# A change to a kernel

A Trainium2 kernel in Tile. Each change is traced through the code before it is run; then its result is given, and at the end why.

## The inputs

From the reference program:

~~~python
kernel_name = 'mk_gnn_resnorm_d1_gnn_r8_4a25e2'
_drawn_inputs = setup_inputs
def setup_inputs(seed: int=0):
    np.random.seed(seed)
    _w = jnp.asarray
    def _rec_inputs():
        import jax
        import jax.numpy as jnp
        _gk = jax.random.key(seed)
        x = -0.0005121 + 1.001 * jax.random.normal(jax.random.fold_in(_gk, 1), (12500, 64), jnp.float32)
        src = jax.random.randint(jax.random.fold_in(_gk, 2), (400000,), 0, 12500, jnp.int32)
        dst = jnp.minimum((12500 * jax.random.uniform(jax.random.fold_in(_gk, 3), (400000,)) ** 2.0).astype(jnp.int32), 99999)
        _o = jnp.argsort(dst, stable=True)
        src = src[_o]
        dst = dst[_o]
        edge_attr_64 = -8.16379e-05 + 0.999858 * jax.random.normal(jax.random.fold_in(_gk, 12), (400000, 64), jnp.float32)
        return (x, src, dst, edge_attr_64)
    x, src, dst, edge_attr_64 = _rec_inputs()
    def _L0_gnn_setup():
        import jax, jax.numpy as jnp
        import numpy as np
        N_NODES = 6250
        N_EDGES = 200000
        HID = 64
        key = jax.random.key(seed)
        ks = jax.random.split(key, 8)
        node_feat = jax.random.normal(ks[0], (N_NODES, HID), dtype=jnp.float32)
        edge_feat = jax.random.normal(ks[1], (N_EDGES, HID), dtype=jnp.float32)
        src = jax.random.randint(ks[2], (N_EDGES,), 0, N_NODES, dtype=jnp.int32)
        dst = jax.random.randint(ks[3], (N_EDGES,), 0, N_NODES, dtype=jnp.int32)
        s1 = 1.0 / np.sqrt(HID)
        s2 = 1.0 / np.sqrt(2 * HID)
        W1 = jax.random.uniform(ks[4], (HID, 2 * HID), jnp.float32, -s1, s1)
        b1 = jax.random.uniform(ks[5], (2 * HID,), jnp.float32, -s1, s1)
        W2 = jax.random.uniform(ks[6], (2 * HID, HID), jnp.float32, -s2, s2)
        b2 = jax.random.uniform(ks[7], (HID,), jnp.float32, -s2, s2)
        return {'node_feat': node_feat, 'edge_feat': edge_feat, 'src': src, 'dst': dst, 'W1': W1, 'b1': b1, 'W2': W2, 'b2': b2}
    _L0_gnn_all = _L0_gnn_setup()
    _L0_gnn_in = {k: v for k, v in _L0_gnn_all.items() if k in ('W1', 'b1', 'W2', 'b2')}
    del _L0_gnn_all
    return {'x': x, 'src': src, 'dst': dst, 'edge_attr_64': edge_attr_64, 'L0_gnn_W1': _L0_gnn_in['W1'], 'L0_gnn_b1': _L0_gnn_in['b1'], 'L0_gnn_W2': _L0_gnn_in['W2'], 'L0_gnn_b2': _L0_gnn_in['b2']}
def setup_inputs(seed=0):
    import zlib
    import numpy as np
    out = dict(_drawn_inputs(seed))
    spreads = {}
    factors = {'L0_gnn_b1': 3.143}
    for name, (base, spread) in spreads.items():
        noise = np.random.default_rng([zlib.crc32(name.encode()), seed]).standard_normal(out[name].shape)
        drawn = base * np.exp(spread * noise) if base else spread * noise
        out[name] = jnp.asarray(drawn.astype(out[name].dtype))
    for name, factor in factors.items():
        out[name] = (out[name] * factor).astype(out[name].dtype)
    return out
~~~

## The kernel

This version passes the check below.

~~~python
from contextlib import ExitStack
import concourse.bass as bass
import concourse.tile as tile
from concourse import mybir
from concourse.masks import make_identity
from concourse._compat import with_exitstack
F32 = mybir.dt.float32
I32 = mybir.dt.int32
AF = mybir.ActivationFunctionType
OP = mybir.AluOpType
AX = mybir.AxisListType
PSUM = bass.MemoryType.PSUM
DRAM = bass.MemoryType.DRAM
N, E, H = 12500, 400000, 64
P = 128
G = 125
K = E // (G * P)
EG = K * P
EPS = 1e-5
@with_exitstack
def gnn(ctx, tc, x, src, dst, ea, w1, b1, w2, b2, out):
    nc = tc.nc
    cp = ctx.enter_context(tc.tile_pool(name="const", bufs=1))
    dp = ctx.enter_context(tc.tile_pool(name="dram", bufs=1, space=DRAM))
    ep = ctx.enter_context(tc.tile_pool(name="edge", bufs=3))
    wk = ctx.enter_context(tc.tile_pool(name="work", bufs=3))
    ohp = ctx.enter_context(tc.tile_pool(name="oh", bufs=4))
    ps = ctx.enter_context(tc.tile_pool(name="ps", bufs=2, space=PSUM))
    ctx.enter_context(tc.manual_schedule())
    agg = dp.tile([N + 256, H], F32, name="agg")
    ident = cp.tile([P, P], F32, name="ident")
    make_identity(nc, ident)
    io256 = cp.tile([P, 256], F32, name="io256")
    nc.gpsimd.iota(io256, pattern=[[1, 256]], base=0, channel_multiplier=0, allow_small_or_imprecise_dtypes=True)
    iop = cp.tile([P, 2], F32, name="iop")
    nc.gpsimd.iota(iop, pattern=[[128, 2]], base=0, channel_multiplier=1, allow_small_or_imprecise_dtypes=True)
    src_i = cp.tile([P, G, K], I32, name="src_i")
    dst_i = cp.tile([P, G, K], I32, name="dst_i")
    nc.sync.dma_start(src_i, src.rearrange("(g p k) -> p g k", p=P, k=K))
    nc.scalar.dma_start(dst_i, dst.rearrange("(g p k) -> p g k", p=P, k=K))
    base_i = cp.tile([1, G], I32, name="base_i")
    nc.vector.tensor_copy(base_i, dst_i[0:1, :, 0])
    nc.vector.memset(base_i[:, 0:1], 0)
    base_f1 = cp.tile([1, G], F32, name="base_f1")
    nc.vector.tensor_copy(base_f1, base_i)
    base_f = cp.tile([P, G], F32, name="base_f")
    nc.gpsimd.partition_broadcast(base_f, base_f1)
    rel = cp.tile([P, G, K], F32, name="rel")
    nc.vector.tensor_tensor(rel, dst_i, base_f[:, :, None].to_broadcast([P, G, K]), OP.subtract)
    delta = cp.tile([P, G], F32, name="delta")
    nc.vector.memset(delta[:, 0:1], -1.0)
    nc.vector.tensor_tensor(delta[:, 1:], base_f[:, 1:], base_f[:, :-1], OP.subtract)
    coh = cp.tile([P, 2, G], F32, name="coh")
    for w in range(2):
        nc.vector.tensor_scalar(coh[:, w, :], delta, iop[:, w:w + 1], None, op0=OP.is_equal)
    prev = None
    eav = ea.rearrange("(g p k) f -> g p (k f)", p=P, k=K)
    for g in range(G):
        et = ep.tile([P, K, H], F32, name="et")
        nc.sync.dma_start(et.rearrange("p k f -> p (k f)"), eav[g])
        gt = ep.tile([P, K, H], F32, name="gt")
        for k in range(K):
            nc.gpsimd.indirect_dma_start(
                out=gt[:, k, :], out_offset=None, in_=x,
                in_offset=bass.IndirectOffsetOnAxis(ap=src_i[:, g, k:k + 1], axis=0))
        nc.vector.tensor_add(et, et, gt)
        pw = [ps.tile([P, H], F32, name=f"pw{w}") for w in range(2)]
        for k in range(K):
            oh = ohp.tile([P, 256], F32, name="oh")
            nc.vector.tensor_scalar(oh, io256, rel[:, g, k:k + 1], None, op0=OP.is_equal)
            for w in range(2):
                nc.tensor.matmul(pw[w], oh[:, w * P:(w + 1) * P], et[:, k, :], start=(k == 0), stop=(k == K - 1))
            if k == K - 2 and prev is not None:
                for w in range(2):
                    nc.tensor.matmul(pw[0][0:1, :], coh[:, w, g:g + 1], prev[:, w, :], start=False, stop=False, skip_group_check=True)
        win = wk.tile([P, 2, H], F32, name="win")
        for w in range(2):
            nc.scalar.copy(win[:, w, :], pw[w])
        prev = win
        b = nc.scalar.value_load(base_i[0:1, g:g + 1], min_val=0, max_val=N - 1)
        nc.scalar.dma_start(agg[bass.ds(b, 256), :].rearrange("(w p) f -> p w f", p=P), win)
    w1s = cp.tile([H, P], F32, name="w1s")
    nc.sync.dma_start(w1s, w1)
    w2s = cp.tile([P, H], F32, name="w2s")
    nc.sync.dma_start(w2s, w2)
    b1s = cp.tile([P, 1], F32, name="b1s")
    nc.sync.dma_start(b1s, b1[:, None])
    b2s = cp.tile([P, H], F32, name="b2s")
    nc.sync.dma_start(b2s, bass.AP(tensor=b2.tensor, offset=b2.offset, ap=[[0, P], [1, H]]))
    eps = cp.tile([P, 1], F32, name="eps")
    nc.vector.memset(eps, EPS)
    for r0 in range(0, N, 512):
        blocks = [(r, min(P, N - r)) for r in range(r0, min(r0 + 512, N), P)]
        nb = len(blocks)
        m = blocks[-1][1]
        at = wk.tile([P, 4, H], F32, name="at")
        xt = wk.tile([P, 4, H], F32, name="xt")
        for t, s, q in ((at, agg, nc.sync), (xt, x, nc.scalar)):
            if m == P:
                q.dma_start(t, s[r0:r0 + 512, :].rearrange("(b p) f -> p b f", p=P))
            else:
                for i, (r, n) in enumerate(blocks):
                    q.dma_start(t[:n, i, :], s[r:r + n, :])
        pt = ps.tile([H, 4, P], F32, name="pt", bufs=1)
        for i, (r, n) in enumerate(blocks):
            nc.tensor.transpose(pt[:, i, :n], at[:n, i, :], ident[:n, :n])
        aT = wk.tile([H, 4, P], F32, name="aT")
        if m < P:
            nc.vector.memset(aT, 0.0)
        for i, (r, n) in enumerate(blocks):
            nc.vector.tensor_copy(aT[:, i, :n], pt[:, i, :n])
        ph = ps.tile([P, 4, P], F32, name="ph", bufs=1)
        nc.tensor.matmul(ph[:, :nb, :], w1s, aT[:, :nb, :], start=True, stop=True)
        hT = wk.tile([P, 4, P], F32, name="hT")
        nc.scalar.activation(hT[:, :nb, :], ph[:, :nb, :], AF.Relu, bias=b1s)
        py = ps.tile([P, 4, H], F32, name="py", bufs=1)
        for i, (r, n) in enumerate(blocks):
            nc.tensor.matmul(py[:n, i, :], hT[:, i, :n], w2s, start=True, stop=True)
            y = wk.tile([P, H], F32, name="y")
            nc.vector.tensor_add(y[:n], py[:n, i, :], b2s[:n])
            nc.vector.tensor_add(y[:n], y[:n], xt[:n, i, :])
            st = wk.tile([P, 6], F32, name="st")
            nc.vector.bn_stats(st[:n], y[:n])
            mv = wk.tile([P, 2], F32, name="mv")
            nc.vector.bn_aggr(mv[:n], st[:n])
            sd = wk.tile([P, 1], F32, name="sd")
            nc.scalar.activation(sd[:n], mv[:n, 1:2], AF.Sqrt, bias=eps[:n])
            nc.vector.reciprocal(sd[:n], sd[:n])
            nc.vector.tensor_scalar(y[:n], y[:n], mv[:n, 0:1], sd[:n], op0=OP.subtract, op1=OP.mult)
            nc.sync.dma_start(out[r:r + n, :], y[:n])
_INS = ["x", "src", "dst", "edge_attr_64", "L0_gnn_W1", "L0_gnn_b1", "L0_gnn_W2", "L0_gnn_b2"]
def kernel(**inputs):
    import numpy as _np
    import concourse.bacc as _bacc
    from concourse.bass_utils import run_bass_kernel_spmd as _run
    nc = _bacc.Bacc("TRN2", target_bir_lowering=False, num_devices=1)
    arrays, args = {}, []
    for name in _INS:
        a = _np.ascontiguousarray(inputs[name])
        arrays[f"in_{name}_dram"] = a
        args.append(nc.dram_tensor(f"in_{name}_dram", a.shape, mybir.dt.from_np(a.dtype), kind="ExternalInput").ap())
    o = nc.dram_tensor("out_0_dram", (N, H), F32, kind="ExternalOutput").ap()
    with tile.TileContext(nc) as tc:
        gnn(tc, *args, o)
    r = _run(nc, [arrays], core_ids=[0])
    return r.results[0]["out_0_dram"]
~~~

## The check

Each version is built for the chip and then run in the instruction-level simulator with its race detector on. The run must end, and the outputs must be finite and agree with the reference within bounds. A version can fail by a data race, a semaphore race, a deadlock, NaN or inf, wrong values, a read of memory that it has not written, or a refusal by the build. The simulator fills memory that was never written with NaN and refuses most reads of bytes that still belong to an earlier tile. Tile gives a tile its slot at its first write; tiles of one tag take their slots in the order in which the code first writes them, while other ready work may be reordered; a deadlock over slots is found when the kernel is built.

## Change 1, to the kernel above

~~~diff
--- before.py
+++ after.py
@@ -17,6 +17,49 @@
 K = E // (G * P)
 EG = K * P
 EPS = 1e-5
+NA = 12800
+def any_order(tc, ctx, x, src, dst, ea, agg, ident, iop):
+    nc = tc.nc
+    with tc.tile_pool(name="gen", bufs=1) as gp, tc.tile_pool(name="gps", bufs=1, space=PSUM) as gps:
+        z = gp.tile([P, NA // P * H], F32, name="z")
+        nc.vector.memset(z, 0.0)
+        nc.sync.dma_start(agg.rearrange("(p a) f -> p (a f)", p=P), z)
+        low = gp.tile([P, P], F32, name="low")
+        nc.gpsimd.iota(low, pattern=[[-1, P]], base=0, channel_multiplier=1, allow_small_or_imprecise_dtypes=True)
+        nc.vector.tensor_scalar(low, low, 0.0, None, op0=OP.is_gt)
+        spare = gp.tile([P, 1], F32, name="spare")
+        nc.vector.tensor_scalar(spare, iop[:, 0:1], float(N), None, op0=OP.add)
+        with tc.For_i(0, E, P) as e0:
+            si = gp.tile([P, 1], I32, name="si")
+            di = gp.tile([P, 1], I32, name="di")
+            et = gp.tile([P, H], F32, name="get")
+            xt = gp.tile([P, H], F32, name="gxt")
+            nc.sync.dma_start(si, src[bass.ds(e0, P)][:, None])
+            nc.sync.dma_start(di, dst[bass.ds(e0, P)][:, None])
+            nc.sync.dma_start(et, ea[bass.ds(e0, P), :])
+            nc.gpsimd.indirect_dma_start(out=xt, out_offset=None, in_=x, in_offset=bass.IndirectOffsetOnAxis(ap=si, axis=0))
+            nc.vector.tensor_add(et, et, xt)
+            df = gp.tile([P, 1], F32, name="df")
+            nc.vector.tensor_copy(df, di)
+            pr = gps.tile([P, P], F32, name="gpr")
+            nc.tensor.transpose(pr, df.to_broadcast([P, P]), ident)
+            same = gp.tile([P, P], F32, name="same")
+            nc.vector.tensor_scalar(same, pr, df, None, op0=OP.is_equal)
+            pm = gps.tile([P, H], F32, name="gpm")
+            nc.tensor.matmul(pm, same, et, start=True, stop=True)
+            bef = gp.tile([P, P], F32, name="bef")
+            nc.vector.tensor_mul(bef, same, low)
+            row = gp.tile([P, 3], F32, name="row")
+            nc.vector.tensor_reduce(row[:, 0:1], bef, AX.X, OP.max)
+            nc.vector.tensor_sub(row[:, 1:2], spare, df)
+            nc.vector.tensor_mul(row[:, 1:2], row[:, 1:2], row[:, 0:1])
+            nc.vector.tensor_add(row[:, 2:3], row[:, 1:2], df)
+            ix = gp.tile([P, 1], I32, name="ix")
+            nc.vector.tensor_copy(ix, row[:, 2:3])
+            old = gp.tile([P, H], F32, name="old")
+            nc.gpsimd.indirect_dma_start(out=old, out_offset=None, in_=agg, in_offset=bass.IndirectOffsetOnAxis(ap=ix, axis=0))
+            nc.vector.tensor_add(old, old, pm)
+            nc.gpsimd.indirect_dma_start(out=agg, out_offset=bass.IndirectOffsetOnAxis(ap=ix, axis=0), in_=old, in_offset=None)
 @with_exitstack
 def gnn(ctx, tc, x, src, dst, ea, w1, b1, w2, b2, out):
     nc = tc.nc
@@ -27,7 +70,7 @@
     ohp = ctx.enter_context(tc.tile_pool(name="oh", bufs=4))
     ps = ctx.enter_context(tc.tile_pool(name="ps", bufs=2, space=PSUM))
     ctx.enter_context(tc.manual_schedule())
-    agg = dp.tile([N + 256, H], F32, name="agg")
+    agg = dp.tile([NA, H], F32, name="agg")
     ident = cp.tile([P, P], F32, name="ident")
     make_identity(nc, ident)
     io256 = cp.tile([P, 256], F32, name="io256")
@@ -53,6 +96,26 @@
     coh = cp.tile([P, 2, G], F32, name="coh")
     for w in range(2):
         nc.vector.tensor_scalar(coh[:, w, :], delta, iop[:, w:w + 1], None, op0=OP.is_equal)
+    dg = cp.tile([G, EG + 1], I32, name="dg")
+    nc.gpsimd.dma_start(dg[:, :EG], dst.rearrange("(g e) -> g e", g=G))
+    nc.vector.memset(dg[:, EG:], N)
+    nc.sync.dma_start(dg[:G - 1, EG:], dst.rearrange("(g e) -> g e", g=G)[1:, 0:1])
+    b0 = cp.tile([G, 1], F32, name="b0")
+    nc.vector.tensor_copy(b0, dg[:, 0:1])
+    nc.vector.memset(b0[0:1], 0.0)
+    vio = cp.tile([G, 4], F32, name="vio")
+    cmp = cp.tile([G, EG], F32, name="cmp")
+    nc.vector.tensor_tensor(cmp, dg[:, :EG], dg[:, 1:], OP.is_gt)
+    nc.vector.tensor_reduce(vio[:, 0:1], cmp, AX.X, OP.max)
+    nc.vector.tensor_scalar(vio[:, 1:2], dg[:, EG - 1:EG], b0, 255.0, op0=OP.subtract, op1=OP.is_gt)
+    nc.vector.tensor_scalar(vio[:, 2:3], dg[:, EG:], b0, 256.0, op0=OP.subtract, op1=OP.is_gt)
+    nc.vector.tensor_reduce(vio[:, 3:4], vio[:, 0:3], AX.X, OP.max)
+    pv = ps.tile([1, G], F32, name="pt", bufs=1)
+    nc.tensor.transpose(pv, vio[:, 3:4], ident[:G, :G])
+    bad_f = cp.tile([1, 1], F32, name="bad_f")
+    nc.vector.tensor_reduce(bad_f, pv, AX.X, OP.max)
+    bad_i = cp.tile([1, 1], I32, name="bad_i")
+    nc.vector.tensor_copy(bad_i, bad_f)
     prev = None
     eav = ea.rearrange("(g p k) f -> g p (k f)", p=P, k=K)
     for g in range(G):
@@ -79,6 +142,9 @@
         prev = win
         b = nc.scalar.value_load(base_i[0:1, g:g + 1], min_val=0, max_val=N - 1)
         nc.scalar.dma_start(agg[bass.ds(b, 256), :].rearrange("(w p) f -> p w f", p=P), win)
+    bad = nc.values_load(bad_i, min_val=0, max_val=1)
+    with tc.If(bad == 1):
+        any_order(tc, ctx, x, src, dst, ea, agg, ident, iop)
     w1s = cp.tile([H, P], F32, name="w1s")
     nc.sync.dma_start(w1s, w1)
     w2s = cp.tile([P, H], F32, name="w2s")
~~~

### Trace

1. The diff, hunk by hunk.
   - Hunk 1 adds `NA = 12800` and `any_order`. It opens SBUF pool `gen` and PSUM pool `gps` (tags `gpr`, `gpm`), zeroes `agg`, and loops over 128 edges at a time with gather, add and scatter.
   - Hunk 2 changes `agg` from 12756 rows to 12800.
   - Hunk 3 adds `dg`, `b0`, `vio`, `cmp`, a PSUM tile `pv` under the name `pt`, `bad_f` and `bad_i`.
   - Hunk 4 loads `bad_i` into registers and wraps `any_order` in `tc.If(bad == 1)`.

2. `agg` rows. The dynamic write is `agg[bass.ds(b, 256), :]` with `max_val=N - 1`, so the worst end is 12499 + 256 = 12755, inside 12800. The tail loop reads `agg` only below row 12500. `agg.rearrange("(p a) f -> p (a f)", p=P)` gives a = 100, so 6400 columns, matching `z` with `NA // P * H` = 6400. The larger buffer breaks nothing.

3. Who writes `dg` before it is read? `dg` is [125, 3201], since EG = 25·128 = 3200. The gpsimd DMA writes columns 0..3199 on 125 partitions, the memset writes column 3200 on all 125, then the sync DMA overwrites column 3200 on partitions 0..123 with the first edge of groups 1..124. Partition 124 keeps N = 12500. The memset and the second DMA overlap, and both are traced accesses of one tile, so Tile orders them. Every column has a writer.

4. Operands of the test.
   - `tensor_tensor(cmp, dg[:, :EG], dg[:, 1:], OP.is_gt)` has two SBUF inputs, both starting at partition 0, so the quadrant hazard of the Trainium skill's VectorE page does not arise. Values stay below 2^24, so the fp32 compare is exact.
   - The scalar forms use `b0` [125,1] fp32 as pointer and an fp32 immediate.
   - `vio` columns 0, 1 and 2 are all written before the reduce into column 3, which itself reads only 0..2.

5. `pv` is [1, 125], written by a transpose of `vio[:, 3:4]` ([125,1]) with `ident[:G, :G]`, all fp32. VectorE reads it from PSUM into `bad_f`; one PSUM input is legal. Its slot is the bank of `pt`. Later `pt` tiles are [64,4,128]; `aT` copies only `[:n]` columns that transposes wrote. No stale bytes of `pv` are read.

6. What does `bad` evaluate to on these inputs? `dst` is the sorted floor of 12500·u². A group is 3200/400000 = 0.008 of the edges. Near the top, the width is about 2·12500·0.008 = 200 nodes; a middle group at u = 0.5 spans about 100; the first spans about 1.
   - `dg[:, EG-1] - b0 > 255` is false everywhere, with a margin of about 55 at the top.
   - Next base minus base > 256 is false, and for the last group 12500 minus about 12301 is about 199.
   - Sorted input makes `cmp` zero.
   So `bad` = 0 and the branch body does not run. The windows' result then stands as before.

7. Is `bad_i` within `min_val=0, max_val=1`? The compares give 0 or 1, max keeps them, and the fp32 to int32 copy is exact. `nc.values_load` comes after the copy in trace order; Tile tracks that read.

8. The untaken body is still built, so its operands count.
   - `tensor_scalar(same, pr, df, ...)` has one PSUM tensor; `tensor_add(old, old, pm)` has one PSUM and one SBUF.
   - gpsimd touches only SBUF and DRAM: `iota` on `low`, indirect DMAs on `xt`, `old` and `agg`. GpSimd has no PSUM operand here.
   - `spare` minus `df` is taken before multiplying by the flag, and `row` is written column by column before each read. Spare rows reach 12500 + 127 = 12627, below 12800.
   - `si`, `di` and `get` have a DMA writer ahead of each read.
   Operand legality shows no fault.

9. SBUF space. Const grows by `dg` 12804 and `cmp` 12800 bytes plus small tiles, over about 42 KB. Edge holds 2·3·6400 = 38400. `gen` adds 25600 plus about 3 KB. With `work` and `oh` the sum is well below 208 KiB.

10. PSUM space. A partition has 8 banks, as the Trainium skill's PSUM page states, and each tile here is padded to one bank. In `ps`, `pw0` and `pw1` are two tags at bufs=2: 4 banks. `pt` is 64 partitions × 2048 bytes: 1 bank. `ph` is 2048 bytes: 1 bank. `py` is 1024 bytes, padded to 1 bank. Total 7. `pv` borrows `pt`, so it adds none.

11. Does `gps` fit beside that? `gpr` is 512 bytes and `gpm` 256 bytes, each padded to a bank, bufs=1: 2 banks. `gps` opens inside `any_order`, while `ps` is open until the kernel's end through `ctx.enter_context`. 7 + 2 = 9 banks against 8. The branch being untaken gives no relief, since slots are settled when the kernel is built.

12. Could the count be 8 or less? If the two `pw` names fell under one tag, `ps` would be 5 banks and the sum 7. The names differ through `name=f"pw{w}"`, and `pv` joining `pt` by name suggests that the name is the tag, so 4 banks stand. If `ps` claimed banks only as each tag is first met, then at the `If` it holds `pw0`, `pw1` and `pt` = 5, `gps` makes 7, and `ph`, `py` come after `gps` closes: 7 again. The printed lines do not show which reservation rule the builder follows.

13. Order and semaphores. `any_order`'s memset-DMA of `agg` follows all the window stores in trace order on the same DRAM tile, as does its scatter before the tail reads; Tile draws those edges. The `If` is a discrete unit, so no instruction of the tail is mixed into it. No semaphore is hand-written.

14. Weighing. Values, races and uninitialised reads all close: the test yields 0 and the old path is intact. What remains is the PSUM sum of step 11, 9 banks with both pools alive, which a build with whole-pool reservation would refuse before anything runs. Step 12 leaves room for a pass under tag-by-tag claiming. The forecast leans to a refusal by the build for PSUM space.

Verdict before the run: the build refuses it (chance of passing: 42 in 100).

### Result

The version was refused by the build.

~~~text
ValueError: Not enough space for pool "gps" with 4 kb per partition, max_allocated=0 in MemoryType.PSUM. There was 1 banks left
  Pool allocated at kernel.py:23
  line 210, in kernel: gnn(tc, *args, o)
~~~

## Trying a fix

Step 11 found this fault. Pool "gps" asks for 4 kb, the two 2 KiB banks of `gpr` and `gpm`, while `ps` holds 7 of 8 banks and leaves 1. The repair must make both tiles share one bank, which their one-after-the-other lifetimes permit.

~~~diff
--- before.py
+++ after.py
@@ -46,5 +46,5 @@
             same = gp.tile([P, P], F32, name="same")
             nc.vector.tensor_scalar(same, pr, df, None, op0=OP.is_equal)
-            pm = gps.tile([P, H], F32, name="gpm")
+            pm = gps.tile([P, H], F32, name="gpr")
             nc.tensor.matmul(pm, same, et, start=True, stop=True)
             bef = gp.tile([P, P], F32, name="bef")
~~~

One name with bufs=1 makes `gps` one bank, so the sum is 8. `pr` is last read by the `same` compare, and the matmul into `pm` needs `same`, so the slot wait follows an existing dependence and cannot deadlock. The remaining risk is a fault hidden behind the refusal: the broadcast transpose, whole tiles given to indirect DMAs, or the loop inside the `If`. A pass is more likely than not. Chance of passing: 74 in 100.

The patched version passed the check.

The run confirms that the build accepts 8 banks and that the outputs agree, though the patched version was not run on a chip. The patch cures the fault: the matmul already waited for the compare that last reads `pr`, so no part of the change and no overlap is lost. By step 6 the branch is not taken, so the values that `any_order` computes remain untested. Sharing one bank is not the only repair, as the word "must" in the try suggests: giving `pw0` and `pw1` one buffer each would also free two banks, at the cost of overlap between groups.

## Why change 1 failed

A PSUM pool takes, while it is open, one bank or more for each tag times its bufs, and the Trainium skill's PSUM page gives 8 banks of 2 KiB per partition. The pool is charged whole: `ph` and `py` count although the code writes them after `any_order`. Before the change `ps` was the only PSUM pool, so its 7 banks fitted.

On a chip. The build refuses this version, so no program exists and nothing reaches a chip.

The trace in hindsight. Steps 10 and 11 decided it, and the message bears out the bank count of step 10.

Step 12 left open whether `ps` claims banks "only as each tag is first met". The result settles that: at the `If` only `pw0`, `pw1` and `pt` had been met, 5 banks, which would have left 3. That doubt was a guess about the builder and held the chance of passing at 42. The patched version's pass agrees with step 6 that the windows' result stands on these inputs.

To carry over. When a change opens a second PSUM pool while an earlier one is still open, round the largest tile of every tag of both pools up to whole 2 KiB banks, multiply by the tag's bufs, and hold the sum against 8, including tags of the open pool that the code first writes only later and tags of a pool opened behind an untaken `tc.If`.
